# A change to a kernel

A Trainium2 kernel in raw Bass. Each change is traced through the code before it is run; then its result is given, and at the end why.

## The inputs

The reference program's inputs, by name, type and shape:

~~~text
x: float32 [16, 128, 128]
ctx_1024: float32 [16, 128, 128]
L0_xattn_w_q: float32 [128, 128]
L0_xattn_b_q: float32 [128]
L0_xattn_w_k: float32 [128, 128]
L0_xattn_b_k: float32 [128]
L0_xattn_w_v: float32 [128, 128]
L0_xattn_b_v: float32 [128]
L0_xattn_w_out: float32 [128, 128]
L0_xattn_b_out: float32 [128]
L0_ffn_router_w: float32 [16, 128]
L0_ffn_router_b: float32 [16]
L0_ffn_expert_w: float32 [16, 128, 128]
L1_xattn_gamma_x: float32 [128]
L1_xattn_beta_x: float32 [128]
L1_xattn_gamma_l: float32 [128]
L1_xattn_beta_l: float32 [128]
L1_xattn_Wq: float32 [128, 512]
L1_xattn_Wkv: float32 [128, 1024]
L1_xattn_Wo: float32 [512, 128]
L1_ffn_Wqkv: float32 [6, 128, 3072]
L1_ffn_q_scale: float32 [6, 64]
L1_ffn_k_scale: float32 [6, 64]
L1_ffn_Wo: float32 [6, 1024, 128]
L1_ffn_ln_g: float32 [6, 128]
L1_ffn_ln_b: float32 [6, 128]
L1_ffn_W1: float32 [6, 128, 682]
L1_ffn_b1: float32 [6, 682]
L1_ffn_W2: float32 [6, 341, 128]
L1_ffn_b2: float32 [6, 128]
~~~

## The kernel

This version passes the check below. Parts that the changes do not touch are left out, as marked.

~~~python
from contextlib import ExitStack
import concourse.bass as bass
from concourse import mybir
F32 = mybir.dt.float32
BF16 = mybir.dt.bfloat16
F32R = mybir.dt.float32r
ALU = mybir.AluOpType
ACT = mybir.ActivationFunctionType
AX = mybir.AxisListType
B, S, D = 16, 128, 128
HALF = D // 2
UNITS = 4 * B
UNROLL = 8
LN_EPS = 1e-5
CREDIT = 1
A_HEADS, A_DIM = 16, 8
EXPERTS, TOP_K, MOE_EPS = 16, 6, 1e-10
C_HEADS, C_DIM = 8, 64
C_INNER = C_HEADS * C_DIM
# ... lines 20 to 25 stand in the diff
QK_SCALE = 8.0
MASKED = -1e30
K_IDENT, K_SHIFT, K_COS, K_SIN, K_COST, K_SINT, K_HEAD = 0, 128, 256, 384, 512, 640, 768
K_ALL = K_HEAD + A_HEADS
class Pipeline:
    def __init__(self, eng, stages, units, unroll, per_batch):
        self.eng, self.stages, self.units, self.unroll, self.per_batch = eng, stages, units, unroll, per_batch
        self.depth = max(skew for skew, _ in stages)
        assert self.depth <= unroll and units % unroll == 0 and unroll % per_batch == 0
    def slot(self, first_unit, first_batch, c):
        for skew, fn in self.stages:
            k = c - skew
            if isinstance(first_unit, int) and not 0 <= first_unit + k < self.units:
                continue
            fn(first_unit + k, first_batch + k // self.per_batch, k % self.unroll)
    def start(self, *slots):
        for c in slots:
            self.slot(0, 0, c)
    def steady(self):
        with self.eng.Fori(1, self.units // self.unroll) as i:
            for c in range(self.unroll):
                self.slot(i * self.unroll, i * (self.unroll // self.per_batch), c)
    def finish(self, *slots):
        for c in slots:
            self.slot(self.units, self.units // self.per_batch, c)
# ... lines 51 to 55 left out
def build(nc, t, out):
    with ExitStack() as ctx:
        def sb(name, shape, dt=F32):
            return ctx.enter_context(nc.sbuf_tensor(name, shape, dt))
        def sem(name):
            return ctx.enter_context(nc.semaphore(name))
        def upto(before, n):
            return before + (max(n, 0) if isinstance(n, int) else n) + CREDIT
        bank = ctx.enter_context(nc.psum_tensor("bank", [128, 8, 512], F32))
        X = sb("X", [128, B, D])
        Y = sb("Y", [128, B, D])
        early = sb("early", [128, 2 * B * D])
        CTX = early[:, 0:B * D].rearrange("p (b n) -> p b n", n=D)
        ew = early[:, B * D:].rearrange("p (e n) -> p e n", n=D)
        l_raw = early[:, 0:3 * L_INNER]
        const = sb("const", [128, K_ALL])
        ident = const[:, K_IDENT:K_IDENT + 128]
        shift_t = const[:, K_SHIFT:K_SHIFT + 128]
        cos_t = const[:, K_COST:K_COST + 128]
        sin_t = const[:, K_SINT:K_SINT + 128]
        head_of = const[:, K_HEAD:K_HEAD + A_HEADS]
# ... lines 77 to 82 stand in the diff
        peak = sb("peak", [128, 2, 4])
        rsum = sb("rsum", [128, 2, 4])
        o = sb("o", [128, 2, 256])
        ln_st = sb("ln_st", [128, 4, 6])
        ln_mv = sb("ln_mv", [128, 4, 2])
        ln_rs = sb("ln_rs", [128, 4])
        n1 = sb("n1", [128, 2, D])
        n2 = sb("n2", [128, 2, D])
        nx = sb("nx", [128, 2, D])
# ... lines 92 to 95 left out
        l_qkT = sb("l_qkT", [128, 2, 512])
        l_oT = sb("l_oT", [128, 2, 8, 128])
        wa_raw = l_sq[:].rearrange("p (k n) -> p k n", n=D)
        waT = sb("waT", [128, 4, D])
        a_bq = sb("a_bq", [128, 1])
        a_bk = sb("a_bk", [128, 1])
# ... lines 102 to 113 stand in the diff
        rb = sb("rb", [128, EXPERTS])
        m_st = sb("m_st", [128, B, 6])
        m_mv = sb("m_mv", [128, B, 2])
        m_rs = sb("m_rs", [128, B])
# ... lines 118 to 128 left out
        m_acc = sb("m_acc", [128, 2, D])
# ... lines 130 to 133 left out
        c_wo = l_qkT[:, 0].rearrange("p (c n) -> p c n", n=D)
        c_x = sb("c_x", [128, 2, D])
        c_g = sb("c_g", [128, 4])
        c_kvT = l_qkT[:, 1].rearrange("p (a b n) -> p a b n", a=2, b=2)
# ... lines 138 to 142 left out
        l_wo = sb("l_wo", [128, L_INNER // 128, D])
        l_sc = sb("l_sc", [128, LAYERS, 2, L_DIM])
        l_tab = sb("l_tab", [128, LAYERS, 2, 2, L_DIM])
        xin = sb("xin", [128, 2, D])
        xsT = sb("xsT", [128, 2, 128])
        l_rot = sb("l_rot", [128, 2, 2, 512])
# ... lines 149 to 155 stand in the diff
        f_b1 = sb("f_b1", [128, 2, len(CHUNKS)])
        f_b2 = sb("f_b2", [128, D])
        f_st = sb("f_st", [128, 4, 6])
        f_mv = sb("f_mv", [128, 4, 2])
        f_rs = sb("f_rs", [128, 4])
        f_n = sb("f_n", [128, 4, D])
        f_nT = sb("f_nT", [128, 2, 512])
        f_ge = sb("f_ge", [128, 2, 512])
        f_h = sb("f_h", [128, 2, len(CHUNKS), 512])
        m_n = f_nT[:].rearrange("p g (a n) -> p g a n", a=4)
        m_mix = f_h[:, :, 0:2].rearrange("p j k (e n) -> p j (k e) n", n=D)
# ... lines 167 to 174 stand in the diff
        def stage_sems(prefix, names):
            made = {n: sem(prefix + n) for n in names.split()}
            stage_all.extend(made.values())
            return made
        core = "s_done peaked sub_done exp_done turned probT_done pv_done rsum_done o_done "
        a = stage_sems("a_", core + "stats ln_stat pool_ln ln_rstd n_done x_turned xT_done proj qk_done v_done "
                 "km_done o_turned oT_done out_done biased res_done")
        m = stage_sems("m_", "stats ln_stat pool_ln ln_rstd n_done turned xT_done logits shifted exp_done g_chain "
                 "gate_done g_copied x_copied low_done high_done scaled mixed sum_chain summed res_done")
        c = stage_sems("c_", core + "stats ln_stat pool_ln ln_rstd n1_done stats2 ln_stat2 pool_ln2 ln_rstd2 n_done "
                 "x_turned kvT_done v_proj v_done qk_proj rot_done evac_done rope_done o_turned oT_done out_done "
                 "res_done y_copied y_stats y_stat y_pool y_rstd y_done")
        l = stage_sems("l_", core + "w_high_done w_split xin_done "
                 "x_turned xs_done x_high_done x_split qk_proj v_proj rot_done sq_done ss_done floored rn_done "
                 "add_done qk_done qk_turned qkT_done v_done o_turned oT_done out_done res_done")
        f = stage_sems("f_", "xs stats stat pool_st rstd n_done turned nT_done hidden gelu_done h_done out_mm yb_done "
                 "y_done")
        block = ctx.enter_context(nc.Block())
        def apart(eng):
            eng.sem_inc(passed[eng.engine], 1)
# ... lines 195 to 197 left out
        def _(sp):
            sp.dma_start(const[:], t["const"]).then_inc(ld_const, 16)
            sp.dma_start(X[:], t["x"].rearrange("b s d -> s b d")).then_inc(ld_x, 16)
            for k, n in enumerate(("w_q", "w_k", "w_v", "w_out")):
                sp.dma_start(wa_raw[:, k, :], t["L0_xattn_" + n]).then_inc(ld_a, 16)
            sp.dma_start(CTX, t["ctx_1024"].rearrange("b s d -> s b d")).then_inc(ld_ctx, 16)
            for dst, n in ((a_bq, "b_q"), (a_bk, "b_k")):
                sp.dma_start(dst[:], t["L0_xattn_" + n].rearrange("(p a) -> p a", a=1)).then_inc(ld_a, 16)
            for dst, n in ((a_bv, "b_v"), (a_bo, "b_out")):
                sp.dma_start(dst[:], t["L0_xattn_" + n].partition_broadcast(128)).then_inc(ld_a, 16)
            sp.dma_start(rw_raw[:], t["L0_ffn_router_w"]).then_inc(ld_m, 16)
            sp.dma_start(rb[:], t["L0_ffn_router_b"].partition_broadcast(128)).then_inc(ld_m, 16)
            sp.dma_start(ew, t["L0_ffn_expert_w"].rearrange("e h d -> h e d")).then_inc(ld_m, 16)
            sp.dma_start(cbf[:], t["const_bf"]).then_inc(ld_c, 16)
            sp.dma_start(c_wq, t["L1_xattn_Wq"]).then_inc(ld_c, 16)
            sp.dma_start(c_wkv, t["L1_xattn_Wkv"]).then_inc(ld_c, 16)
            heads = "p (h s n) -> p h s n"
            for s in range(2):
                sp.dma_start(c_wks.rearrange(heads, s=2, n=C_DIM // 2)[:, :, s],
# ... lines 217 to 250 stand in the diff
            sp.wait_ge(stored, 64)
        FW_DMAS = 5 + 2 * len(CHUNKS) + 1
        @block.gpsimd
        def _(pool):
# ... lines 255 to 261 stand in the diff
            def rstd(dst, var, chain, n, done):
                apart(pool)
                pool.tensor_scalar(dst, var, LN_EPS, None, ALU.add).then_inc(chain, 1)
                pool.wait_ge(chain, upto(0, n + 1))
                pool.tensor_tensor(dst, dst, minus_half[:, 0:dst.shape[1]], ALU.pow).then_inc(done, 1)
# ... lines 267 to 270 left out
            def a_mask_k(u, b, j):
# ... lines 272 to 274 left out
                pool.tensor_tensor(a_km[:, j % 2], a_k[:, j // 4, None, :].broadcast_to([128, 4, 128]),
                                   head_of[:, 4 * g:4 * g + 4, None].broadcast_to([128, 4, 128]),
                                   ALU.mult).then_inc(a["km_done"], 1)
# ... lines 278 to 285 left out
            def m_sum(u, b, j):
# ... lines 287 to 295 left out
                pool.tensor_tensor(m_acc[:, j], mix[:, 0:D], mix[:, D:2 * D], ALU.add).then_inc(m["summed"], 1)
# ... lines 297 to 362 left out
            first = attention(0)
# ... lines 364 to 371 left out
        def _(pe):
            def turn(s, base, u, j):
                pe.wait_ge(s["exp_done"], upto(base, u + 1))
                pe.wait_ge(s["probT_done"], upto(base, u))
                for h in range(4):
                    ins = pe.transpose(bank[:, 5, h * 128:(h + 1) * 128], prob[:, j % 2, h * 128:(h + 1) * 128],
                                       ident)
                ins.then_inc(s["turned"], 1)
# ... lines 380 to 461 left out
            def c_turn_x(u, b, j):
                if j % 4 == 0:
# ... lines 464 to 467 left out
                    pe.transpose(bank[:, 2, 128:256], n2[:, k], ident).then_inc(c["x_turned"], 1)
            def c_values(u, b, j):
                tile = j % 4
                if tile < 2:
                    pe.wait_ge(c["kvT_done"], upto(0, b + 1))
                    pe.wait_ge(c["v_done"], upto(0, b * 2 + tile))
# ... lines 474 to 485 left out
            def c_scores(u, b, j):
                pe.wait_ge(c["evac_done"], upto(0, u + 1))
                pe.wait_ge(c["rope_done"], upto(0, u + 1))
                pe.wait_ge(c["sub_done"], upto(0, u))
# ... lines 490 to 493 left out
            def c_pv(u, b, j):
                pe.wait_ge(c["probT_done"], upto(0, u + 1))
                pe.wait_ge(c["v_done"], upto(0, b * 2 + 2))
                pe.wait_ge(c["o_done"], upto(0, u))
# ... lines 498 to 503 left out
                ins.then_inc(c["pv_done"], 1)
            def c_turn_o(u, b, j):
                pe.wait_ge(c["o_done"], upto(0, u + 1))
                pe.wait_ge(c["oT_done"], upto(0, u))
                pe.wait_ge(c["res_done"], upto(0, b))
                pe.transpose(bank[:, 7, 0:128], o[:, j % 2, 0:128], ident).then_inc(c["o_turned"], 1)
            def c_output(u, b, j):
                if j % 4 == 3:
# ... lines 512 to 514 left out
                    ins.then_inc(c["out_done"], 1)
# ... lines 516 to 519 left out
            def attention(ly):
                ub, bb = ly * UNITS, ly * B
                def l_turn_x(u, b, j):
                    if j % 4 == 0:
# ... lines 524 to 527 left out
                        pe.transpose(bank[:, 7, 384:512], xin[:, j // 4], ident).then_inc(l["x_turned"], 1)
                def l_project(u, b, j):
# ... lines 530 to 538 left out
                    pe.wait_ge(l["v_done"], upto(ub, u))
# ... lines 540 to 543 left out
                def l_turn_qk(u, b, j):
                    pe.wait_ge(l["qk_done"], upto(ub, u + 1))
                    pe.wait_ge(l["qkT_done"], upto(ub, u))
                    for n in range(4):
# ... lines 548 to 576 stand in the diff
                    pe.wait_ge(l["o_done"], upto(ub, u + 1))
                    pe.wait_ge(l["oT_done"], upto(ub, u))
                    pe.wait_ge(l["res_done"], upto(bb, b))
                    turned = b + (r + 6) // 4 + 1
                    if isinstance(turned, int):
                        turned = min(turned, B)
                    pe.wait_ge(l["xs_done"], upto(bb * 2, turned * 2))
                    for p in range(2):
                        ins = pe.transpose(bank[:, 7, p * 128:(p + 1) * 128], o[:, j % 2, p * 128:(p + 1) * 128],
                                           ident)
                    ins.then_inc(l["o_turned"], 1)
                def l_output(u, b, j):
                    if j % 4 == 3:
                        pe.wait_ge(l["oT_done"], upto(ub, u + 1))
                        turned = b + 3
                        if isinstance(turned, int):
                            turned = min(turned, B)
                        pe.wait_ge(l["xs_done"], upto(bb * 2, turned * 2))
                        for p in range(8):
# ... lines 596 to 604 stand in the diff
                    v = bank[:, 1, :].rearrange("p (a n) -> p a n", a=4)
                    yg = Y[:, 4 * g:4 * g + 4, :]
                    pe.wait_ge(l["res_done"], upto(0, ly * B + 4 * g + 4))
                    if g == 0:
                        pe.wait_ge(l["v_done"], upto(ub, UNITS))
                    else:
                        pe.wait_ge(f["n_done"], upto(0, fb + g))
                    pe.matmul(v[:, :, 0:HALF], ident, yg[:, :, 0:HALF], start=True, stop=True)
                    pe.matmul(v[:, :, HALF:], shift_t, yg[:, :, HALF:], start=True, stop=True).then_inc(f["xs"], 1)
                def f_turn(g):
                    pe.wait_ge(f["n_done"], upto(0, fb + g + 1))
                    if g == 0:
                        pe.wait_ge(l["qkT_done"], upto(ub, UNITS))
                    pe.wait_ge(f["nT_done"], upto(0, fb + g))
                    for n in range(4):
                        ins = pe.transpose(bank[:, 2, n * 128:(n + 1) * 128], f_n[:, n], ident)
                    ins.then_inc(f["turned"], 1)
                def f_hidden(g, k):
                    c0, n = CHUNKS[k]
# ... lines 624 to 626 left out
                    if i == 0:
                        pe.wait_ge(l["sub_done"], upto(ub, UNITS))
                    if i == 1:
                        pe.wait_ge(l["probT_done"], upto(ub, UNITS))
                        pe.wait_ge(l["o_done"], upto(ub, UNITS))
                    at = 3 + i % 2 * 2
# ... lines 633 to 635 left out
                def f_out(g):
# ... lines 637 to 639 left out
                    pe.wait_ge(f["y_done"], upto(0, fb + g))
# ... lines 641 to 648 left out
            def rest_of_layer(ly, att, nxt):
# ... lines 650 to 654 left out
                pe.wait_ge(ld_fw, (ly + 1) * (16 * FW_DMAS))
# ... lines 656 to 661 left out
                for g in range(4):
                    if g > 0:
                        hidden(g, 0)
                    if g == 3 and nxt is not None:
                        pe.wait_ge(l["w_split"], upto(0, (ly + 2) * W_CHUNKS))
                        pe.wait_ge(ld_lw, (ly + 2) * 16)
# ... lines 668 to 675 left out
                    if g == 2 and nxt is not None:
                        pe.wait_ge(f["y_done"], upto(0, ly * 4 + 2))
# ... lines 678 to 680 left out
                        shift(g + 2)
                if nxt is not None:
                    nxt.start(3)
                output(3)
# ... lines 685 to 690 stand in the diff
            pe.wait_ge(c["res_done"], upto(0, B - 1))
            first.start(0)
            pe.wait_ge(l["w_split"], upto(0, W_CHUNKS))
            pe.wait_ge(c["evac_done"], upto(0, UNITS))
            pe.wait_ge(c["v_done"], upto(0, 2 * B))
            first.start(1)
            pe.wait_ge(l["xs_done"], upto(0, 2))
            second.finish(4)
            first.start(2)
            second.finish(5, 6)
            pe.wait_ge(c["oT_done"], upto(0, UNITS))
            pe.wait_ge(c["res_done"], upto(0, B))
            pe.wait_ge(ld_lw, 16)
            first.start(*range(3, UNROLL))
            with pe.Fori(0, LAYERS - 1) as ly:
# ... lines 706 to 708 left out
        def _(act):
            def exp(s, base, u, j, scale):
                act.wait_ge(s["sub_done"], upto(base, u + 1))
                act.wait_ge(s["turned"], upto(base, u - 1))
                act.activation(prob[:, j % 2, :], sm[:, j % 2, :], ACT.Exp, scale=scale).then_inc(s["exp_done"], 1)
            def copy_prob(s, base, u, j):
                act.wait_ge(s["turned"], upto(base, u + 1))
                act.wait_ge(s["pv_done"], upto(base, u - 1))
                act.activation(probT[:, j % 2, :], bank[:, 5, :], ACT.Copy).then_inc(s["probT_done"], 1)
# ... lines 718 to 721 left out
            act.activation(rwT[:], bank[:, 1, 0:EXPERTS], ACT.Copy).then_inc(w_copied, 1)
# ... lines 723 to 737 left out
            def a_copy_o(u, b, j):
                if j % 4 == 3:
                    act.wait_ge(a["o_turned"], upto(0, b + 1))
                    act.wait_ge(a["out_done"], upto(0, b))
                    act.activation(a_oT[:, j // 4], bank[:, 7, 0:128], ACT.Copy).then_inc(a["oT_done"], 1)
# ... lines 743 to 745 left out
            for g in range(4):
                act.wait_ge(m["turned"], upto(0, g + 1))
# ... lines 748 to 750 left out
            def m_copy_x(u, b, j):
                act.wait_ge(m["high_done"], upto(0, b - 1))
                act.activation(m_x[:, j], one(m_xT, b), ACT.Copy).then_inc(m["x_copied"], 1)
            def m_scale(u, b, j):
# ... lines 755 to 757 left out
                for e in range(EXPERTS // 2):
                    y = bank[:, 4 * j + e // 4, e % 4 * D:(e % 4 + 1) * D]
                    if e == 0:
                        ins = act.activation(m_mix[:, j, e], y, ACT.Identity, bias=m_g[:, j, EXPERTS:],
                                             scale=m_g[:, j, e:e + 1])
# ... lines 763 to 765 left out
            def m_exp(u, b, j):
                if isinstance(b, int) and b == 0:
                    act.wait_ge(m["shifted"], upto(0, 1))
                    act.activation(m_e[:].rearrange("p b e -> p (b e)"), m_lg[:].rearrange("p b e -> p (b e)"), ACT.Exp)\
                       .then_inc(m["exp_done"], 1)
            drive(act, [(0, m_copy_x), (0, m_exp), (1, m_scale)], B, 2, 1)
            act.wait_ge(ld_c, 16 * 10)
            def c_copy_x(u, b, j):
                if j % 4 == 0:
# ... lines 775 to 778 left out
                    for tile in range(2):
                        ins = act.activation(c_kvT[:, k, tile], bank[:, 2, tile * 128:(tile + 1) * 128], ACT.Identity,
                                             bias=c_g[:, 2 * tile + 1:2 * tile + 2],
                                             scale=c_g[:, 2 * tile:2 * tile + 1])
                    ins.then_inc(c["kvT_done"], 1)
            def c_copy_v(u, b, j):
                tile = j % 4
                if tile < 2:
                    act.wait_ge(c["v_proj"], upto(0, b * 2 + tile + 1))
                    act.wait_ge(c["pv_done"], upto(0, u - tile - 4))
                    act.activation(c_v[:, j // 4, tile, :, 0:C_DIM],
                                   bank[:, 1, :].rearrange("p (h n) -> p h n", n=C_DIM), ACT.Copy)\
                       .then_inc(c["v_done"], 1)
            def c_copy_qk(u, b, j):
# ... lines 793 to 796 left out
                act.activation(c_k[:, j % 2, 128:256], bank[:, 0, 256:384], ACT.Copy).then_inc(c["evac_done"], 1)
            def c_copy_o(u, b, j):
                act.wait_ge(c["o_turned"], upto(0, u + 1))
                act.wait_ge(c["out_done"], upto(0, b))
                act.activation(c_oT[:, j // 4, j % 4], bank[:, 7, 0:128], ACT.Copy).then_inc(c["oT_done"], 1)
            second = Pipeline(act, [(3, c_copy_x), (4, c_copy_qk), (4, c_copy_v),
                                    (6, lambda u, b, j: copy_prob(c, 0, u, j)), (7, c_copy_o),
                                    (5, lambda u, b, j: exp(c, 0, u, j, 1.0))], UNITS, UNROLL, 4)
            second.start(*range(UNROLL))
            second.steady()
            def attention(ly):
                ub, bb = ly * UNITS, ly * B
                def l_copy_x(u, b, j):
                    if j % 4 == 0:
                        k = j // 4
                        act.wait_ge(l["x_turned"], upto(bb, b + 1))
                        act.wait_ge(l["x_split"], upto(bb, b - 1))
                        act.activation(xsT[0:HALF, k], bank[0:HALF, 7, 384:512], ACT.Copy).then_inc(l["xs_done"], 1)
                        act.activation(xsT[HALF:, k, 1:], bank[HALF:, 7, 384:511], ACT.Copy).then_inc(l["xs_done"], 1)
# ... lines 816 to 826 stand in the diff
                    act.wait_ge(l["ss_done"], upto(ub, u))
                    act.activation(l_sq[:], bank[:, 0, :], ACT.Square).then_inc(l["sq_done"], 1)
                def l_copy_qk(u, b, j):
                    act.wait_ge(l["qk_turned"], upto(ub, u + 1))
                    act.wait_ge(l["s_done"], upto(ub, u - 1))
                    act.activation(l_qkT[:, j % 2], bank[:, 2, :], ACT.Copy).then_inc(l["qkT_done"], 1)
                def l_copy_o(u, b, j):
                    g = j % 4
                    act.wait_ge(l["o_turned"], upto(ub, u + 1))
# ... lines 836 to 844 stand in the diff
                    act.wait_ge(f["turned"], upto(0, fb + g + 1))
                    act.wait_ge(f["hidden"], upto(ly * 12, 3 * (g - 1)))
                    act.activation(f_nT[:, g % 2], bank[:, 2, :], ACT.Identity, bias=f_g[:, 1:2],
                                   scale=f_g[:, 0:1]).then_inc(f["nT_done"], 1)
                def f_gelu(g, k):
# ... lines 850 to 853 left out
                    act.activation(f_ge[0:n, i % 2], bank[0:n, 3 + i % 2 * 2, :], ACT.Gelu,
                                   bias=f_b1[0:n, 1, k:k + 1]).then_inc(f["gelu_done"], 1)
                return f_copy_n, f_gelu
            def rest_of_layer(ly, att, nxt):
# ... lines 858 to 860 left out
                act.wait_ge(ld_fw, (ly + 1) * (16 * FW_DMAS))
# ... lines 862 to 865 left out
                for g in range(4):
# ... lines 867 to 876 left out
                    if g < 3 and nxt is not None:
                        act.wait_ge(ld_raw, (ly + 2) * 16)
                        act.wait_ge(l["v_proj"], upto(0, (ly + 1) * UNITS))
# ... lines 880 to 885 left out
            def high_weights(ly, piece):
                at = slice(512 * piece, 512 * piece + 512)
                act.activation(w_high[:, at], l_raw[:, at], ACT.Copy).then_inc(l["w_high_done"], 1)
            first = attention(0)
            second.finish(0)
            act.wait_ge(ld_raw, 16)
# ... lines 892 to 899 left out
            first.start(*range(3, UNROLL))
            with act.Fori(0, LAYERS - 1) as ly:
                rest_of_layer(ly, attention(ly), attention(ly + 1))
            rest_of_layer(LAYERS - 1, attention(LAYERS - 1), None)
        @block.vector
        def _(dve):
            def normalise(dst, src, k, done):
                dve.tensor_scalar(dst, src, ln_mv[:, k, 0:1], ln_rs[:, k:k + 1], ALU.subtract, ALU.mult)\
                   .then_inc(done, 1)
            def find_peaks(s, base, u, j, scores, blocks):
                dve.wait_ge(s["s_done"], upto(base, u + 1))
                dve.tensor_reduce(peak[:, j % 2, 0:blocks], scores, AX.X, ALU.max).then_inc(s["peaked"], 1)
            def subtract_peaks(s, base, u, j, scores):
                k, (_, p, q, w) = j % 2, scores.shape
# ... lines 914 to 920 stand in the diff
                subtract_peaks(s, base, u, j, scores)
            def invert_sums(s, base, u, j, heads, width):
                ov = bank[:, 6, 0:heads * (width + 1)].rearrange("p (h n) -> p h n", h=heads)
                dve.wait_ge(s["pv_done"], upto(base, u + 1))
                dve.reciprocal(rsum[:, j % 2, 0:heads], ov[:, :, width]).then_inc(s["rsum_done"], 1)
            def divide(s, base, u, j, heads, width, dst):
                ov = bank[:, 6, 0:heads * (width + 1)].rearrange("p (h n) -> p h n", h=heads)
                dve.wait_ge(s["rsum_done"], upto(base, u + 1))
                dve.tensor_tensor(dst, ov[:, :, 0:width], rsum[:, j % 2, 0:heads, None]
                                  .broadcast_to([128, heads, width]), ALU.mult).then_inc(s["o_done"], 1)
# ... lines 931 to 946 left out
            def a_values(u, b, j):
                if j % 4 == 0:
                    dve.wait_ge(a["proj"], upto(0, b + 1))
                    dve.wait_ge(a["pv_done"], upto(0, u - 4))
                    dve.tensor_tensor(a_v[:, j // 4, :, 0:A_DIM],
                                      bank[:, 1, 0:128].rearrange("p (h n) -> p h n", n=A_DIM),
                                      a_bv[:].rearrange("p (h n) -> p h n", n=A_DIM), ALU.add).then_inc(a["v_done"], 1)
# ... lines 954 to 965 left out
            def a_residual(u, b, j):
                if j % 4 == 3:
                    k = j // 4
                    dve.wait_ge(a["out_done"], upto(0, b + 1))
# ... lines 970 to 986 left out
            def m_norm(g):
                dve.wait_ge(m["ln_rstd"], upto(0, g + 1))
                dve.wait_ge(m["turned"], upto(0, g - 1))
# ... lines 990 to 1048 left out
            def m_mix_in(u, b, j):
# ... lines 1050 to 1052 left out
                half = EXPERTS // 2
# ... lines 1054 to 1088 left out
            def c_rotate(u, b, j):
# ... lines 1090 to 1092 left out
                dve.tensor_tensor(c_r[:, k, 1], bank[:, 0, 384:512], sin_t, ALU.mult).then_inc(c["rot_done"], 1)
# ... lines 1094 to 1102 left out
            def c_residual(u, b, j):
                if j % 4 == 3:
                    k = j // 4
                    dve.wait_ge(c["out_done"], upto(0, b + 1))
                    dve.tensor_tensor(one(X, b), one(X, b), bank[:, 7, 128:256], ALU.add).then_inc(c["res_done"], 1)
                    dve.wait_ge(c["res_done"], upto(0, b + 1))
                    dve.tensor_scalar(c_x[:, k], one(X, b), 1.0, None, ALU.mult).then_inc(c["y_copied"], 1)
# ... lines 1110 to 1122 left out
            def attention(ly):
# ... lines 1124 to 1126 left out
                def l_copy_in(u, b, j):
                    if j % 4 == 0:
                        dve.wait_ge(l["x_turned"], upto(bb, b - 1))
                        dve.tensor_scalar(xin[:, j // 4], one(Y, b), 1.0, None, ALU.mult).then_inc(l["xin_done"], 1)
                def l_split_x(u, b, j):
# ... lines 1132 to 1136 left out
                def l_rotate(u, b, j):
# ... lines 1138 to 1140 left out
                    shape = [128, 2, 4, L_DIM]
                    dve.tensor_tensor(l_rot[:, k, 0].rearrange("p (q h n) -> p q h n", q=2, h=4),
                                      bank[:, 0, :].rearrange("p (q h n) -> p q h n", q=2, h=4),
                                      table(0)[:, :, None, :].broadcast_to(shape), ALU.mult)
                    shape = [128, 2, 4, 2, L_DIM // 2]
                    dve.tensor_tensor(
                        l_rot[:, k, 1].rearrange("p (q h s n) -> p q h s n", q=2, h=4, s=2),
                        bank[:, 0, :].rearrange("p (q h s n) -> p q h s n", q=2, h=4, s=2)[:, :, :, ::-1, :],
                        table(1).rearrange("p q (s n) -> p q s n", s=2)[:, :, None].broadcast_to(shape),
                        ALU.mult).then_inc(l["rot_done"], 1)
                def l_sum_squares(u, b, j):
                    k = j % 2
                    dve.wait_ge(l["sq_done"], upto(ub, u + 1))
# ... lines 1154 to 1177 stand in the diff
                    dve.wait_ge(f["xs"], upto(0, fb + g + 1))
                    v = bank[:, 1, :].rearrange("p (a n) -> p a n", a=4)
                    apart(dve)
                    for q in range(4):
# ... lines 1182 to 1184 left out
                    apart(dve)
# ... lines 1186 to 1188 left out
                def f_norm(g):
                    v = bank[:, 1, :].rearrange("p (a n) -> p a n", a=4)
                    dve.wait_ge(f["rstd"], upto(0, fb + g + 1))
                    dve.wait_ge(f["turned"], upto(0, fb + g))
# ... lines 1193 to 1196 left out
                def f_gated(g, k):
# ... lines 1198 to 1201 left out
                    dve.scalar_tensor_tensor(f_h[0:n, g % 2, k], bank[0:n, 4 + i % 2 * 2, :], f_b1[0:n, 0, k:k + 1],
                                             f_ge[0:n, i % 2], ALU.add, ALU.mult).then_inc(f["h_done"], 1)
                def f_residual(g):
# ... lines 1205 to 1207 left out
                    dve.tensor_tensor(yg, yg, bank[:, 7, :], ALU.add).then_inc(f["y_done"], 1)
                return f_stats, f_norm, f_gated, f_residual
            def rest_of_layer(ly, att, nxt):
# ... lines 1211 to 1217 left out
                dve.wait_ge(ld_fw, (ly + 1) * (16 * FW_DMAS))
# ... lines 1219 to 1221 left out
                for g in range(4):
# ... lines 1223 to 1234 left out
                    if g == 2 and nxt is not None:
                        dve.wait_ge(f["y_done"], upto(0, ly * 4 + 1))
# ... lines 1237 to 1249 left out
                else:
                    dve.wait_ge(f["y_done"], upto(0, ly * 4 + 4))
                    nxt.start(4, 5, 6, 7)
            def add_up(g):
                s = slice(4 * g, 4 * g + 4)
                dve.wait_ge(f["y_done"], upto(0, (LAYERS - 1) * 4 + g + 1))
                dve.tensor_tensor(X[:, s, :], X[:, s, :], Y[:, s, :], ALU.add).then_inc(summed, 1)
            def low_weights(ly, piece):
                at = slice(512 * piece, 512 * piece + 512)
# ... lines 1259 to 1261 left out
            first = attention(0)
# ... lines 1263 to 1283 left out
def constants():
# ... lines 1285 to 1290 left out
    half = np.arange(0, L_DIM, 2, dtype=f)
# ... lines 1292 to 1296 left out
    scale = base[None, :] ** ((t - S // 2) / f(WINDOW // 2))[:, None]
    scale = np.concatenate([scale, scale], -1)
# ... lines 1299 to 1325 left out
~~~

## The check

Each version is built for the chip and then run in the instruction-level simulator with its race detector on. The run must end, and the outputs must be finite and agree with the reference within bounds. A version can fail by a data race, a semaphore race, a deadlock, NaN or inf, wrong values, a read of memory that it has not written, or a refusal by the build. The simulator fills memory that was never written with NaN and refuses most reads of bytes that still belong to an earlier tile.

## Change 1, to the kernel above

~~~diff
--- before.py
+++ after.py
@@ -20,6 +20,8 @@
 LAYERS, L_HEADS, L_DIM, WINDOW = 6, 16, 64, 32
 L_INNER = L_HEADS * L_DIM
 W_CHUNKS = 3 * L_INNER // 512
+BAND = 2 * WINDOW
+WINDOWS = S // WINDOW
 PIECES = ((0, 1), (2, 3, 4), (5,))
 FF = int(D * 4 * 2 / 3)
 CHUNKS = [(c, min(128, FF - c)) for c in range(0, FF, 128)]
@@ -77,6 +79,7 @@
         cbf = sb("cbf", [128, 384], BF16)
         ident_bf, mask_bf = cbf[:, 0:128], cbf[:, 128:384]
         minus_half = sb("minus_half", [128, 8])
+        l_mask = sb("l_mask", [128, 2 * BAND], BF16)
         sm = sb("sm", [128, 2, 512])
         prob = sb("prob", [128, 2, 512])
         probT = sb("probT", [128, 2, 512])
@@ -102,12 +105,13 @@
         a_bv = sb("a_bv", [128, D])
         a_bo = sb("a_bo", [128, D])
         xcT = sb("xcT", [128, 2, 2, 128])
-        a_q = sb("a_q", [128, 2, 128])
-        a_k = sb("a_k", [128, 2, 128])
-        a_km = sb("a_km", [128, 2, 4, 128])
+        stash = sb("stash", [128, 2 * 2 * 4 * 2 * (L_DIM + 1)])
+        a_km = stash[:, 0:1024].rearrange("p (k h n) -> p k h n", k=2, h=4)
+        l_v2, l_v3 = (stash[:, 1040 * k:1040 * (k + 1)].rearrange("p (b u r n) -> p b u r n", b=2, u=4, r=2)
+                      for k in range(2))
+        a_q, a_k, a_o, a_oT = (stash[:, 1040 + 256 * k:1296 + 256 * k].rearrange("p (k n) -> p k n", k=2)
+                               for k in range(4))
         a_v = sb("a_v", [128, 2, A_HEADS, A_DIM + 1])
-        a_o = sb("a_o", [128, 2, D])
-        a_oT = sb("a_oT", [128, 2, D])
         a_y = sb("a_y", [128, 2, D])
         rw_raw = sb("rw_raw", [EXPERTS, D])
         rwT = sb("rwT", [128, EXPERTS])
@@ -149,7 +153,7 @@
         l_ss = sb("l_ss", [128, 2, 8])
         l_rn = sb("l_rn", [128, 2, 8])
         l_qk = sb("l_qk", [128, 2, 512])
-        l_v = sb("l_v", [128, UNROLL, 4, L_DIM + 1])
+        l_v = sb("l_v", [128, 2, 2, 4, 2, L_DIM + 1])
         f_w1 = sb("f_w1", [128, 2 * FF])
         f_w2 = sb("f_w2", [128, len(CHUNKS), D])
         f_g = sb("f_g", [128, 2])
@@ -167,8 +171,10 @@
         ld_const, ld_x, ld_ctx, ld_a = (sem(n) for n in ("ld_const", "ld_x", "ld_ctx", "ld_a"))
         ld_m, ld_c, ld_sc, ld_raw, ld_lw, ld_fw = (sem(n) for n in ("ld_m", "ld_c", "ld_sc", "ld_raw", "ld_lw", "ld_fw"))
         preset = sem("preset")
+        ld_mask, moved = sem("ld_mask"), sem("moved")
         tables = sem("tables")
-        passed = {nc.vector.engine: sem("passed_dve"), nc.gpsimd.engine: sem("passed_pool")}
+        passed = {nc.vector.engine: sem("passed_dve"), nc.gpsimd.engine: sem("passed_pool"),
+                  nc.tensor.engine: sem("passed_pe"), nc.sync.engine: sem("passed_sp")}
         w_turned, w_copied = sem("w_turned"), sem("w_copied")
         summed, stored = sem("summed"), sem("stored")
         stage_all = []
@@ -217,34 +223,71 @@
                              t["L1_xattn_Wkv"][:, 0:C_INNER].rearrange(heads, s=2, n=C_DIM // 2)[:, :, 1 - s])\
                   .then_inc(ld_c, 16)
             sp.dma_start(c_wo, t["L1_xattn_Wo"].rearrange("(c p) n -> p c n", p=128)).then_inc(ld_c, 16)
+            for w in range(WINDOWS):
+                first = max(w - 1, 0) * WINDOW
+                rows = slice(w * WINDOW, (w + 1) * WINDOW)
+                for p in range(2):
+                    sp.dma_start(l_mask[rows, p * BAND:(p + 1) * BAND],
+                                 t["const_bf"][rows, 128 + first:128 + first + BAND]).then_inc(ld_mask, 16)
             for k, n in enumerate(("gamma_x", "beta_x", "gamma_l", "beta_l")):
                 sp.dma_start(c_g[:, k:k + 1], t["L1_xattn_" + n].rearrange("(p a) -> p a", a=1)).then_inc(ld_c, 16)
             for k, n in enumerate(("q_scale", "k_scale")):
                 sp.dma_start(l_sc[:, :, k, :], t["L1_ffn_" + n].partition_broadcast(128)).then_inc(ld_sc, 16)
             sp.wait_ge(m["high_done"], upto(0, B))
             sp.wait_ge(c["n1_done"], upto(0, B))
-            with sp.Fori(0, LAYERS) as ly:
-                def layer(n):
-                    x = t["L1_ffn_" + n]
-                    v = x[bass.ds(ly, 1)]
-                    return v.rearrange("a b c -> (a b) c") if len(x.shape) == 3 else v.rearrange("a b -> (a b)")
-                sp.wait_ge(l["w_split"], upto(0, ly * W_CHUNKS))
-                sp.dma_start(l_raw, layer("Wqkv")).then_inc(ld_raw, 16)
-                sp.wait_ge(l["out_done"], upto(0, ly * B))
-                sp.dma_start(l_wo[:], layer("Wo").rearrange("(c p) n -> p c n", p=128)).then_inc(ld_lw, 16)
-                sp.wait_ge(f["y_done"], upto(0, ly * 4))
-                sp.dma_start(f_w1[:], layer("W1")).then_inc(ld_fw, 16)
+            def layer(name, ly):
+                x = t["L1_ffn_" + name]
+                v = x[bass.ds(ly, 1)]
+                return v.rearrange("a b c -> (a b) c") if len(x.shape) == 3 else v.rearrange("a b -> (a b)")
+            def load_projections(ly):
+                sp.dma_start(l_raw, layer("Wqkv", ly)).then_inc(ld_raw, 16)
+            def load_output(ly):
+                sp.dma_start(l_wo[:], layer("Wo", ly).rearrange("(c p) n -> p c n", p=128)).then_inc(ld_lw, 16)
+            def load_feed_forward(ly):
+                sp.dma_start(f_w1[:], layer("W1", ly)).then_inc(ld_fw, 16)
                 full = FF // 128 * 128
                 sp.dma_start(f_w2[:, 0:full // 128, :],
-                             layer("W2")[0:full].rearrange("(c p) n -> p c n", p=128)).then_inc(ld_fw, 16)
-                sp.dma_start(f_w2[0:FF - full, full // 128, :], layer("W2")[full:FF]).then_inc(ld_fw, 16)
-                sp.dma_start(f_g[:, 0:1], layer("ln_g").rearrange("(p a) -> p a", a=1)).then_inc(ld_fw, 16)
-                sp.dma_start(f_g[:, 1:2], layer("ln_b").rearrange("(p a) -> p a", a=1)).then_inc(ld_fw, 16)
+                             layer("W2", ly)[0:full].rearrange("(c p) n -> p c n", p=128)).then_inc(ld_fw, 16)
+                sp.dma_start(f_w2[0:FF - full, full // 128, :], layer("W2", ly)[full:FF]).then_inc(ld_fw, 16)
+                sp.dma_start(f_g[:, 0:1], layer("ln_g", ly).rearrange("(p a) -> p a", a=1)).then_inc(ld_fw, 16)
+                sp.dma_start(f_g[:, 1:2], layer("ln_b", ly).rearrange("(p a) -> p a", a=1)).then_inc(ld_fw, 16)
                 for s in range(2):
                     for k, (c0, n) in enumerate(CHUNKS):
-                        sp.dma_start(f_b1[0:n, s, k:k + 1], layer("b1")[s * FF + c0:s * FF + c0 + n]
+                        sp.dma_start(f_b1[0:n, s, k:k + 1], layer("b1", ly)[s * FF + c0:s * FF + c0 + n]
                                      .rearrange("(p a) -> p a", a=1)).then_inc(ld_fw, 16)
-                sp.dma_start(f_b2[:], layer("b2").partition_broadcast(128)).then_inc(ld_fw, 16)
+                sp.dma_start(f_b2[:], layer("b2", ly).partition_broadcast(128)).then_inc(ld_fw, 16)
+            def move_values(ub, b, k):
+                sp.wait_ge(l["v_done"], upto(ub, 4 * b + 4))
+                apart(sp)
+                if not isinstance(b, int) or b >= 2:
+                    sp.wait_ge(l["pv_done"], upto(ub, 4 * b - 4))
+                    apart(sp)
+                for dst, half, at in ((l_v2, 0, 32), (l_v2, 1, 32), (l_v3, 0, 64), (l_v3, 1, 0)):
+                    sp.dma_start(dst[64 * half:64 * half + 64, k], l_v[at:at + 64, k, half]).then_inc(moved, 16)
+            def serve_layer(ly, last):
+                ub = ly * UNITS
+                if not last:
+                    sp.wait_ge(l["w_split"], upto(0, (ly + 1) * W_CHUNKS))
+                    apart(sp)
+                    load_projections(ly + 1)
+                for b in range(2):
+                    move_values(ub, b, b)
+                with sp.Fori(1, B // 2) as i:
+                    for k in range(2):
+                        move_values(ub, 2 * i + k, k)
+                if not last:
+                    sp.wait_ge(l["out_done"], upto(0, (ly + 1) * B))
+                    apart(sp)
+                    load_output(ly + 1)
+                    sp.wait_ge(f["y_done"], upto(0, (ly + 1) * 4))
+                    apart(sp)
+                    load_feed_forward(ly + 1)
+            load_projections(0)
+            load_output(0)
+            load_feed_forward(0)
+            with sp.Fori(0, LAYERS - 1) as ly:
+                serve_layer(ly, False)
+            serve_layer(LAYERS - 1, True)
             for g in range(4):
                 sp.wait_ge(summed, g + 1)
                 sp.dma_start(out[4 * g:4 * g + 4].rearrange("b s d -> s b d"), X[:, 4 * g:4 * g + 4]).then_inc(stored, 16)
@@ -255,7 +298,7 @@
             pool.memset(minus_half[:], -0.5)
             pool.memset(a_v[:, :, :, A_DIM:], 1.0)
             pool.memset(c_v[:, :, :, :, C_DIM:], 1.0)
-            pool.memset(l_v[:, :, :, L_DIM:], 1.0)
+            pool.memset(l_v[:, :, :, :, :, L_DIM:], 1.0)
             pool.memset(m_p[:, :, EXPERTS:], -1.0)
             pool.memset(xsT[:, :, 0:1], 0.0).then_inc(preset, 1)
             pool.wait_ge(preset, 1)
@@ -548,29 +591,49 @@
                         ins = pe.transpose(bank[:, 2, n * 128:(n + 1) * 128],
                                            l_qk[:, j % 2, n * 128:(n + 1) * 128], ident)
                     ins.then_inc(l["qk_turned"], 1)
+                def l_turn(u, b, j):
+                    pe.wait_ge(l["exp_done"], upto(ub, u + 1))
+                    pe.wait_ge(l["probT_done"], upto(ub, u))
+                    pe.wait_ge(l["o_done"], upto(ub, u))
+                    for r in range(2):
+                        ins = pe.transpose(bank[:, 5, r * 128:(r + 1) * 128], prob[:, j % 2, r * 128:(r + 1) * 128],
+                                           ident)
+                    ins.then_inc(l["turned"], 1)
                 def l_scores(u, b, j):
                     pe.wait_ge(l["qkT_done"], upto(ub, u + 1))
                     pe.wait_ge(l["sub_done"], upto(ub, u))
                     for r in range(2):
-                        pe.matmul(bank[:, 3 + r, 0:256], ident_bf, mask_bf, start=True, stop=False,
+                        pe.matmul(bank[:, 3 + r, 0:2 * BAND], ident_bf, l_mask[:], start=True, stop=False,
                                   skip_group_check=True)
                     for p in range(2):
-                        for r in range(2):
-                            rows = slice(64 * r, 64 * r + 64)
-                            ins = pe.matmul(bank[:, 3 + r, 128 * p:128 * p + 128],
-                                            l_qkT[rows, j % 2, 128 * p:128 * p + 128],
-                                            l_qkT[rows, j % 2, 256 + 128 * p:384 + 128 * p],
-                                            start=False, stop=True, skip_group_check=True)
+                        for w in range(WINDOWS):
+                            keys = 256 + 128 * p + max(w - 1, 0) * WINDOW
+                            queries = 128 * p + w * WINDOW
+                            for r in range(2):
+                                rows = slice(64 * r, 64 * r + 64)
+                                ins = pe.matmul(bank[w * WINDOW:(w + 1) * WINDOW, 3 + r, BAND * p:BAND * (p + 1)],
+                                                l_qkT[rows, j % 2, queries:queries + WINDOW],
+                                                l_qkT[rows, j % 2, keys:keys + BAND],
+                                                start=False, stop=True, skip_group_check=True)
                     ins.then_inc(l["s_done"], 1)
                 def l_pv(u, b, j):
                     pe.wait_ge(l["probT_done"], upto(ub, u + 1))
-                    pe.wait_ge(l["v_done"], upto(ub, u + 1))
                     pe.wait_ge(l["o_done"], upto(ub, u))
-                    w = L_DIM + 1
-                    for h in range(4):
-                        n = h % 2 * 2 + h // 2
-                        ins = pe.matmul(bank[:, 6, h * w:(h + 1) * w], probT[:, j % 2, n * 128:(n + 1) * 128],
-                                        l_v[:, j, h, :], start=True, stop=True)
+                    if j % 4 == 0:
+                        pe.wait_ge(moved, (ly * B + b + 1) * 64)
+                    apart(pe)
+                    k, g = j // 4, j % 4
+                    values = ((l_v[:, k, 0], l_v[:, k, 0], l_v2[:, k], l_v3[:, k]),
+                              (l_v3[:, k], l_v3[:, k], l_v2[:, k], l_v[:, k, 1]))
+                    for r in range(2):
+                        for w in range(WINDOWS):
+                            for p in range(2):
+                                rows = slice(64 * p, 64 * p + 64)
+                                at = 256 + (L_DIM + 1) * r
+                                ins = pe.matmul(bank[w * WINDOW:(w + 1) * WINDOW, 6 - p, at:at + L_DIM + 1],
+                                                probT[rows, j % 2, 128 * r + w * WINDOW:128 * r + (w + 1) * WINDOW],
+                                                values[p][w][rows, g, r], start=True, stop=True,
+                                                skip_group_check=True)
                     ins.then_inc(l["pv_done"], 1)
                 def l_turn_o(u, b, j):
                     r = j % 4
@@ -596,9 +659,8 @@
                             ins = pe.matmul(bank[:, 7, 256:384], l_oT[:, j // 4, p], l_wo[:, p],
                                             start=p == 0, stop=p == 7)
                         ins.then_inc(l["out_done"], 1)
-                return Pipeline(pe, [(6, lambda u, b, j: turn(l, ub, u, j)), (4, l_scores), (7, l_turn_o), (6, l_pv),
-                                     (3, l_turn_qk), (7, l_output), (0, l_turn_x), (1, l_project)],
-                                UNITS, UNROLL, 4)
+                return Pipeline(pe, [(6, l_turn), (1, l_project), (4, l_scores), (6, l_pv), (3, l_turn_qk),
+                                     (7, l_turn_o), (7, l_output), (0, l_turn_x)], UNITS, UNROLL, 4)
             def feed_forward(ly, last):
                 fb, ub = ly * 4, ly * UNITS
                 def f_shift(g):
@@ -685,6 +747,7 @@
                 if nxt is not None:
                     pe.wait_ge(f["y_done"], upto(0, ly * 4 + 4))
                     nxt.start(4, 5, 6, 7)
+            pe.wait_ge(ld_mask, 16 * 2 * WINDOWS)
             first = attention(0)
             second.finish(0, 1, 2, 3)
             pe.wait_ge(c["oT_done"], upto(0, UNITS - 3))
@@ -816,11 +879,20 @@
                         act.wait_ge(l["xs_done"], upto(bb * 2, b * 2 + 2))
                         act.wait_ge(l["v_proj"], upto(ub, u - 4))
                         act.activation(xs_part[:, 0, k], xsT[:, k], ACT.Copy).then_inc(l["x_high_done"], 1)
+                def l_exp(u, b, j):
+                    act.wait_ge(l["sub_done"], upto(ub, u + 1))
+                    act.wait_ge(l["turned"], upto(ub, u - 1))
+                    act.activation(prob[:, j % 2, 0:4 * BAND], sm[:, j % 2, 0:4 * BAND], ACT.Exp, scale=QK_SCALE)\
+                       .then_inc(l["exp_done"], 1)
+                def l_copy_prob(u, b, j):
+                    act.wait_ge(l["turned"], upto(ub, u + 1))
+                    act.wait_ge(l["pv_done"], upto(ub, u - 1))
+                    act.activation(probT[:, j % 2, 0:256], bank[:, 5, 0:256], ACT.Copy).then_inc(l["probT_done"], 1)
                 def l_copy_v(u, b, j):
                     act.wait_ge(l["v_proj"], upto(ub, u + 1))
                     act.wait_ge(l["pv_done"], upto(ub, u - 7))
-                    act.activation(l_v[:, j, :, 0:L_DIM],
-                                   bank[:, 1, 0:256].rearrange("p (h n) -> p h n", n=L_DIM), ACT.Copy)\
+                    act.activation(l_v[:, j // 4, :, j % 4, :, 0:L_DIM],
+                                   bank[:, 1, 0:256].rearrange("p (h r n) -> p h r n", h=2, r=2), ACT.Copy)\
                        .then_inc(l["v_done"], 1)
                 def l_square(u, b, j):
                     act.wait_ge(l["qk_proj"], upto(ub, u + 1))
@@ -836,9 +908,8 @@
                     act.wait_ge(l["out_done"], upto(bb, b))
                     act.activation(l_oT[:, j // 4, 2 * g:2 * g + 2].rearrange("p a n -> p (a n)"),
                                    bank[:, 7, 0:256], ACT.Copy).then_inc(l["oT_done"], 1)
-                return Pipeline(act, [(6, lambda u, b, j: copy_prob(l, ub, u, j)), (1, l_copy_x),
-                                      (5, lambda u, b, j: exp(l, ub, u, j, QK_SCALE)), (7, l_copy_o), (3, l_copy_qk),
-                                      (1, l_square), (1, l_copy_v)], UNITS, UNROLL, 4)
+                return Pipeline(act, [(6, l_copy_prob), (1, l_copy_x), (5, l_exp), (1, l_square), (1, l_copy_v),
+                                      (3, l_copy_qk), (7, l_copy_o)], UNITS, UNROLL, 4)
             def feed_forward(ly):
                 fb = ly * 4
                 def f_copy_n(g):
@@ -914,7 +985,7 @@
                 dve.wait_ge(s["exp_done"], upto(base, u - 1))
                 dve.wait_ge(s["peaked"], upto(base, u + 1))
                 peaks = peak[:, k, 0:p * q].rearrange("p (a b) -> p a b", a=p)[:, :, :, None]
-                dve.tensor_tensor(sm[:, k].rearrange("p (a b n) -> p a b n", a=p, b=q), scores,
+                dve.tensor_tensor(sm[:, k, 0:p * q * w].rearrange("p (a b n) -> p a b n", a=p, b=q), scores,
                                   peaks.broadcast_to([128, p, q, w]), ALU.subtract).then_inc(s["sub_done"], 1)
             def shift_scores(s, base, u, j, scores, blocks):
                 find_peaks(s, base, u, j, scores, blocks)
@@ -1154,24 +1225,33 @@
                     dve.wait_ge(l["rn_done"], upto(ub, u - 1))
                     dve.tensor_reduce(l_ss[:, k], l_sq[:].rearrange("p (h n) -> p h n", n=L_DIM), AX.X, ALU.add)\
                        .then_inc(l["ss_done"], 1)
+                scores = bank[:, 3:5, 0:2 * BAND].rearrange("p a (b n) -> p a b n", b=2)
                 def l_peaks(u, b, j):
-                    find_peaks(l, ub, u, j, bank[:, 3:5, 0:256].rearrange("p a (b n) -> p a b n", b=2), 4)
+                    find_peaks(l, ub, u, j, scores, 4)
                 def l_floor(u, b, j):
                     dve.wait_ge(l["ss_done"], upto(ub, u + 1))
                     apart(dve)
                     dve.tensor_scalar(l_ss[:, j % 2], l_ss[:, j % 2], 1e-24, None, ALU.max).then_inc(l["floored"], 1)
                 def l_shift(u, b, j):
-                    subtract_peaks(l, ub, u, j, bank[:, 3:5, 0:256].rearrange("p a (b n) -> p a b n", b=2))
+                    subtract_peaks(l, ub, u, j, scores)
                 def l_divide(u, b, j):
+                    ov = bank[:, 5:7, 256:256 + 2 * (L_DIM + 1)].rearrange("p a (r n) -> p a r n", r=2)
+                    sums = rsum[:, j % 2, 0:4].rearrange("p (a r) -> p a r", a=2)
                     dve.wait_ge(l["o_turned"], upto(ub, u - 1))
-                    invert_sums(l, ub, u, j, 4, L_DIM)
-                    divide(l, ub, u, j, 4, L_DIM, o[:, j % 2].rearrange("p (h n) -> p h n", n=L_DIM))
+                    dve.wait_ge(l["pv_done"], upto(ub, u + 1))
+                    dve.reciprocal(sums, ov[:, :, :, L_DIM]).then_inc(l["rsum_done"], 1)
+                    dve.wait_ge(l["rsum_done"], upto(ub, u + 1))
+                    dve.tensor_tensor(o[:, j % 2].rearrange("p (a r n) -> p a r n", a=2, r=2)[:, ::-1],
+                                      ov[:, :, :, 0:L_DIM],
+                                      sums[:, :, :, None].broadcast_to([128, 2, 2, L_DIM]), ALU.mult)\
+                       .then_inc(l["o_done"], 1)
                 def l_residual(u, b, j):
                     if j % 4 == 3:
                         dve.wait_ge(l["out_done"], upto(bb, b + 1))
                         dve.tensor_tensor(one(Y, b), one(Y, b), bank[:, 7, 256:384], ALU.add).then_inc(l["res_done"], 1)
-                return Pipeline(dve, [(0, l_copy_in), (1, l_split_x), (4, l_peaks), (2, l_floor), (4, l_shift), (6, l_divide),
-                                      (7, l_residual), (1, l_rotate), (1, l_sum_squares)], UNITS, UNROLL, 4)
+                return Pipeline(dve, [(0, l_copy_in), (1, l_split_x), (2, l_floor), (1, l_rotate), (4, l_peaks),
+                                      (4, l_shift), (1, l_sum_squares), (6, l_divide), (7, l_residual)],
+                                UNITS, UNROLL, 4)
             def feed_forward(ly):
                 fb = ly * 4
                 def f_stats(g):
~~~

### Trace

1. Hunks in order.
 - Constants: BAND=64, WINDOWS=4.
 - `l_mask` is added, bf16 [128,128].
 - `stash` (2080 fp32) now carries `a_km`, `a_q`, `a_k`, `a_o`, `a_oT`, `l_v2`, `l_v3`.
 - `l_v` becomes [128,2,2,4,2,65].
 - Semaphores `ld_mask`, `moved` and `passed` for PE and SP are added.
 - SP gets eight mask loads, split weight loads, `move_values` and `serve_layer`.
 - The pool memset is re-indexed.
 - PE gets `l_turn`, banded `l_scores`, a new `l_pv` on banks 5 and 6, a new stage order and a wait on `ld_mask`.
 - ACT gets `l_exp`, `l_copy_prob`, a re-indexed `l_copy_v` and a new order.
 - DVE: `sm` is sliced, `l_divide` is rewritten, and the order changes.

2. Space and aliasing. `stash` is 8320 B against 4096+4·1024=8192 B removed; `l_mask` adds 256 B; `l_v` stays 2080 elements. Growth is 384 B, and the total cannot be formed. `a_km` ends at 1024 and the other four occupy 1040..2064, so these are disjoint. Could a `moved` DMA overwrite live `a_` data? SP first waits for `c["n1_done"]` of all batches, then `l["v_done"]`, which ACT raises after PE's layer projection. PE's `a_` reads precede that in program order, and its consumption orders the writers of those buffers. Closed.

3. Mask. Window w loads `const_bf[rows, 128+first : +64]`, first = 0,0,32,64. The highest column is 256, inside 384. Eight DMAs give 128, equal to `16 * 2 * WINDOWS`. Both 64-column copies are filled for all rows. The mask's contents are left out; the names WINDOW=32 and the key ranges fit a one-window look-back, but the printed lines do not prove it.

4. Scores. The mask matmul starts banks 3 and 4, columns 0..127, all quadrants. Each banded matmul then accumulates in quadrant w, columns 64p..64p+63, with `start=False`. The Trainium skill's PSUM page says bits are held per quadrant and column, so every banded element adds onto the mask. Row tile r writes only bank 3+r, so the two row tiles never share a bank. Starts at 0/32/64/96 are tile positions the skill's TensorE page allows.

5. Layout of heads. `sm` holds r·128+p·64+n, 256 values; `l_exp` reads exactly 256. `l_turn` puts key (p,n) on partition 64p+n and query on column 128r+q. For p=0, w=0,1 use `l_v[0:64]`, w=2 uses `l_v2[0:64]` (keys 32..95), w=3 uses `l_v3[0:64]` (keys 64..127). For p=1, w=0,1 use `l_v3[64:128]`, filled from `at=0`; w=2 uses `l_v2[64:128]` from 32; w=3 uses `l_v[64:128]`, half 1. All match `max(w-1,0)*32`. Head 2p+r agrees with the old n = h%2·2+h//2. The ones column travels in each copied 65-wide row.

6. Division. `ov` covers banks 5 and 6, columns 256..385; bank 5 is p=1, bank 6 is p=0. The `[:, ::-1]` on `o` returns p=1 to columns 128..255. Sums index (a,r) on both sides. The order is right.

7. Can bank 5 collide between engines? `l_turn(u)` waits `probT_done` u and `o_done` u, so ACT's and DVE's reads for u-1 are finished. `l_pv(u)` waits `probT_done` u+1, so ACT is out before PE writes columns 256+. DVE waits `pv_done` u+1, and ACT's next read waits for `l_turn(u+1)`, which waits for that DVE read. In the feed-forward, bank 5 use at i==1 waits `probT_done` and `o_done` of all UNITS. PV row tiles p=0 and p=1 go to banks 6 and 5, never one bank. Closed by the `o_done` wait in `l_turn`.

8. Can `moved` be met by the wrong DMAs? Each batch adds 4·16=64, and SP does not wait for batch b to land before issuing b+1. The skill's DMA page warns exactly of shared semaphores. Batch b+1's DMAs need `v_done` 4b+8, so unit 4b+7's projection, issued by PE in slot 4b+8 (skew 1). PE's wait for batch b sits at unit 4b, slot 4b+6 (skew 6). Hence that wait has passed before the next DMAs can exist: b=0, slot 6 against 8; b=7, 34 against 36; b=14, 62 against 64. Batch 0 of a next layer needs slot 4, after `y_done`, later than batch 15's wait. Closed by program order on PE.

9. Reuse of value buffers. `move_values` for b≥2 waits `pv_done` 4b-4, the end of batch b-2, the last reader of slot k. For b=0,1 there is no such wait; but `l_copy_v` waits `upto(ub, max(u-7,0))`, hence all earlier layers' PV, before `v_done` rises. `l_copy_v(u)` overwriting `l_v` waits for PV of u-8, which came after PE saw batch b-2 `moved`; the DMA's reads are done. PV's dropped `v_done` wait is covered by the move's wait for 4b+4.

10. Does SP stall anyone? `serve_layer(ly)` first waits `w_split` (ly+1)·W_CHUNKS, reached before that layer's slots 4 onward (PE waits on it too). Then moves run; `out_done` and `y_done` follow. The next layer's PV slot is behind the same `y_done`, so no cycle forms. `ld_raw`, `ld_lw` and `ld_fw` counts per layer are unchanged.

11. Stage order, slot c. PE: turn(c-6) needs exp(c-6) and divide(c-7) from slot c-1; project(c-1) needs the split, early on DVE; scores(c-4) needs earlier `sub_done`; pv(c-6) needs ACT's first stage. ACT exp(c-5) needs shift from slot c-1. DVE rotate(c-1) follows PE's project, peaks(c-4) PE's scores, sum_squares ACT's square. On PE `l_turn_x` stays after `l_turn_o` and `l_output`, so the `turned` counts hold. Hidden waits of `l_project` and `l_rotate` are not shown, and no printed line makes a circle.

12. Weighing. No printed line yields a fault. The riskiest new access is PE's read of `l_v2`/`l_v3` under the shared `moved` count; it is closed by the projection of unit 4b+7 following that wait on PE. Remaining doubt is the builder's view of 64-row by 32-column fp32 tiles and the unseen mask. The forecast is a pass.

Verdict before the run: it passes the check (chance of passing: 77 in 100).

### Result

The version passed the check. It also gave the right result on a Trainium2 chip.

## Why change 1 passed

A near version failed with a data race:

~~~text
PsumBankConflict: PSUM bank conflict (core 0): PE WRITE(bank) and the earlier DVE READ(bank) both use PSUM bank 3, partitions 0-31, and nothing orders them: the earlier instruction is DVE instruction #1328 and engine PE is only synchronized with DVE instructions through #1327.
Prior Instruction I-7763 : DVE TensorReduce wait:S[l_s_done]>=3 out=[dt.float32@peak_set+4:[[8, 128], [1, 4]]] in=[dt.float32@bank_set+1664:[[4096, 128], [512, 2], [64, 2], [1, 64]]] op=AluOpType.max axis=AxisListType.X  update:S[l_peaked]++1
[cut]
~~~

From that version to this one (the hunks that bear on the fault; 2 others are left out):

~~~diff
--- before.py
+++ after.py
@@ -596,4 +595,5 @@
                     pe.wait_ge(l["exp_done"], upto(ub, u + 1))
                     pe.wait_ge(l["probT_done"], upto(ub, u))
+                    pe.wait_ge(l["o_done"], upto(ub, u))
                     for r in range(2):
                         ins = pe.transpose(bank[:, 5, r * 128:(r + 1) * 128], prob[:, j % 2, r * 128:(r + 1) * 128],
@@ -602,8 +602,7 @@
                 def l_scores(u, b, j):
                     pe.wait_ge(l["qkT_done"], upto(ub, u + 1))
-                    pe.wait_ge(l["sub_done"], upto(ub, u - 1))
-                    at = j % 2 * 2 * BAND
+                    pe.wait_ge(l["sub_done"], upto(ub, u))
                     for r in range(2):
-                        pe.matmul(bank[:, 3 + r, at:at + 2 * BAND], ident_bf, l_mask[:], start=True, stop=False,
+                        pe.matmul(bank[:, 3 + r, 0:2 * BAND], ident_bf, l_mask[:], start=True, stop=False,
                                   skip_group_check=True)
                     for p in range(2):
@@ -613,6 +612,5 @@
                             for r in range(2):
                                 rows = slice(64 * r, 64 * r + 64)
-                                ins = pe.matmul(bank[w * WINDOW:(w + 1) * WINDOW, 3 + r,
-                                                     at + BAND * p:at + BAND * (p + 1)],
+                                ins = pe.matmul(bank[w * WINDOW:(w + 1) * WINDOW, 3 + r, BAND * p:BAND * (p + 1)],
                                                 l_qkT[rows, j % 2, queries:queries + WINDOW],
                                                 l_qkT[rows, j % 2, keys:keys + BAND],
@@ -1228,9 +1226,7 @@
                     dve.tensor_reduce(l_ss[:, k], l_sq[:].rearrange("p (h n) -> p h n", n=L_DIM), AX.X, ALU.add)\
                        .then_inc(l["ss_done"], 1)
-                def scores(j):
-                    at = j % 2 * 2 * BAND
-                    return bank[:, 3:5, at:at + 2 * BAND].rearrange("p a (b n) -> p a b n", b=2)
+                scores = bank[:, 3:5, 0:2 * BAND].rearrange("p a (b n) -> p a b n", b=2)
                 def l_peaks(u, b, j):
-                    find_peaks(l, ub, u, j, scores(j), 4)
+                    find_peaks(l, ub, u, j, scores, 4)
                 def l_floor(u, b, j):
                     dve.wait_ge(l["ss_done"], upto(ub, u + 1))
@@ -1238,5 +1234,5 @@
                     dve.tensor_scalar(l_ss[:, j % 2], l_ss[:, j % 2], 1e-24, None, ALU.max).then_inc(l["floored"], 1)
                 def l_shift(u, b, j):
-                    subtract_peaks(l, ub, u, j, scores(j))
+                    subtract_peaks(l, ub, u, j, scores)
                 def l_divide(u, b, j):
                     ov = bank[:, 5:7, 256:256 + 2 * (L_DIM + 1)].rearrange("p a (r n) -> p a r n", r=2)
~~~

The easiest break is PSUM banks 3 and 4. PE writes them for unit u while DVE may still read unit u-1. `pe.wait_ge(l["sub_done"], upto(ub, u))` closes this: all subtractions through unit u-1 must be finished. `subtract_peaks` waits for `peaked` first, so the peak reduction of u-1 is finished too.

The near version waited only for `upto(ub, u - 1)` and alternated column halves with `at = j % 2 * 2 * BAND`. Its message names a DVE TensorReduce waiting `l_s_done` >= 3, which with CREDIT 1 is unit 1. Its offset 1664 is 3·512+128: bank 3, column 128, the odd half. The conflicting PE write is likely unit 2's mask matmul, on columns 0 to 127 of the same bank. Disjoint columns do not help: the Trainium skill's PSUM page says engines must be kept apart by bank and quadrant, not by address.

Bank 5 is the next place: `l_turn` writes it while DVE may still be dividing, and the added `pe.wait_ge(l["o_done"], upto(ub, u))` orders that. The near version lacks that line; whether it would also fail there was not tested, since the run stopped at bank 3. The `moved` count holds because a next batch's DMAs need a projection that PE issues after its own wait.

The trace in hindsight. The forecast was right. Step 7 rightly closed bank 5 by `o_done`, and step 12 rested mainly on the `moved` argument of step 8. The trace never tested DVE's reads of banks 3 and 4 against the next unit's scores: step 4 looked only at accumulation bits, row tiles and tile positions, and step 11 used `sub_done` only for deadlock. That is the place where the near version broke. Steps 3, 10 and 11 leaned partly on left-out lines (mask contents, other waits). The result settles, for the simulator and the chip run, the doubts over the mask and over 64-row by 32-column tiles.

To carry over. When a change double-buffers or packs results by columns inside one PSUM bank, check that a wait still separates the engines by bank and quadrant, since disjoint columns do not.
